# A change to a kernel

A Trainium2 kernel in Tile. Each change is traced through the code before it is run; then its result is given, and at the end why.

## The inputs

From the reference program:

~~~python
kernel_name = 'mk_adaln_ffn_d4_seqx_r4_0d8495'
~~~

The reference program's inputs, by name, type and shape:

~~~text
x: float32 [2, 1024, 256]
cond_1024: float32 [2, 256]
mask_SxS_bk0: bool [1024, 1024]
L0_cond_weight: float32 [256, 256]
L0_ffn_gate_w: float32 [256, 32]
L0_ffn_shared_gate_w: float32 [256, 512]
L0_ffn_shared_up_w: float32 [256, 512]
L0_ffn_shared_down_w: float32 [512, 256]
L0_ffn_routed_gate_w: float32 [32, 256, 512]
L0_ffn_routed_up_w: float32 [32, 256, 512]
L0_ffn_routed_down_w: float32 [32, 512, 256]
L1_cond_Wq: float32 [256, 256]
L1_cond_Wk: float32 [256, 256]
L1_cond_Wv: float32 [256, 256]
L1_cond_Wt: float32 [256, 256]
L1_cond_Wo: float32 [256, 256]
L1_ffn_sim_matrix: float32 [256, 16]
L1_ffn_gates: float32 [16]
L1_ffn_q_proj: float32 [16, 256, 128]
L1_ffn_k_proj: float32 [16, 256, 128]
L1_ffn_v_proj: float32 [16, 256, 128]
L1_ffn_o_proj: float32 [16, 128, 256]
L2_cond_W_router: float32 [8, 512]
L2_cond_router_bias: float32 [8]
L2_cond_s_w1: float32 [2, 512, 256]
L2_cond_s_w3: float32 [2, 512, 256]
L2_cond_s_w2: float32 [2, 256, 512]
L2_cond_r_w1: float32 [8, 256, 256]
L2_cond_r_w2: float32 [8, 256, 256]
L2_ffn_gate_W: float32 [8, 256]
L2_ffn_w1_e: float32 [8, 256, 1024]
L2_ffn_w3_e: float32 [8, 256, 1024]
L2_ffn_w2_e: float32 [8, 1024, 256]
L2_ffn_w1_s: float32 [8, 256, 128]
L2_ffn_w3_s: float32 [8, 256, 128]
L2_ffn_w2_s: float32 [8, 128, 256]
L3_cond_router_W: float32 [512, 8]
L3_cond_router_bias: float32 [8]
L3_cond_w1: float32 [256, 512]
L3_cond_w3: float32 [256, 512]
L3_cond_w2: float32 [512, 256]
L3_cond_W1e: float32 [8, 256, 256]
L3_cond_W2e: float32 [8, 256, 256]
L3_ffn_Wg: float32 [256, 16]
L3_ffn_W1: float32 [16, 256, 512]
L3_ffn_b1: float32 [16, 512]
L3_ffn_W2: float32 [16, 512, 256]
L3_ffn_b2: float32 [16, 256]
~~~

## The kernel

This version passes the check below. Parts that the changes do not touch are left out, as marked.

~~~python
from contextlib import ExitStack
from itertools import chain
import concourse.bass as bass
import concourse.tile as tile
from concourse import mybir
from concourse._compat import with_exitstack
from concourse.masks import make_identity
F32 = mybir.dt.float32
I32 = mybir.dt.int32
U32 = mybir.dt.uint32
U8 = mybir.dt.uint8
BF16 = mybir.dt.bfloat16
# ... lines 13 to 17 left out
P = 128
D = 256
DR = D + 2
# ... lines 21 to 31 left out
class Ring:
    def __init__(self, t, n):
        self.t, self.n, self.i, self.held = t, n, 0, set()
    def take(self, m=1, hold=None):
        while self.i + m > self.n or self.held & set(range(self.i, self.i + m)):
            self.i = self.i + 1 if self.i + m < self.n else 0
        i, self.i = self.i, self.i + m
        if hold is not None:
# ... lines 40 to 48 left out
    def tile(self, shape, dtype, name, tag):
        i = self.c.get(tag, 0)
        self.c[tag] = i + 1
        j = 2 * ("ew1", "ew3", "ew2").index(tag) + i % 2
        ap = self.t[:, j * 2048:(j + 1) * 2048]
        if dtype != F32:
            ap = ap.bitcast(dtype)
        if len(shape) == 3:
            ap = ap.rearrange("p (a b) -> p a b", b=shape[2])
        return ap
# ... lines 59 to 62 left out
def _consts(k):
# ... lines 64 to 68 left out
    k.before = cp.tile([P, P], F32, name="before")
# ... lines 70 to 94 left out
    k.part = cp.tile([P, 3], F32, name="part")
    nc.vector.tensor_single_scalar(k.part[:, 1:2], k.tok[:, 0:1], 64.0, ALU.is_ge)
    nc.vector.tensor_single_scalar(k.part[:, 2:3], k.tok[:, 0:1], 96.0, ALU.is_ge)
    nc.vector.tensor_scalar(k.part[:, 0:1], k.part[:, 1:2], -1.0, 1.0, ALU.mult, ALU.add)
    nc.vector.tensor_sub(k.part[:, 1:2], k.part[:, 1:2], k.part[:, 2:3])
# ... lines 100 to 161 left out
def _ranks(k, psum, M, cum, E, name, ref):
    R = psum.tile([P, E, NT], F32, name=name + "_R", tag="mm")
    cnt = psum.tile([P, E], F32, name=name + "_cnt", tag="mm")
    mm = k.nc.tensor.matmul
    for i in (mm(cnt, k.ones, cum[:, :, NT], start=True, stop=True),
              mm(R, k.before, M, start=True, stop=False),
              mm(R, k.ones, cum[:, :, 0:NT], start=False, stop=True)):
        if ref is not None:
            _behind(k, i, ref)
    return R, cnt, i
def _route(k, pool, got, oh, E, T, nslots, first, most, name):
    nc = k.nc
    R, cnt, _ = got
# ... lines 175 to 195 left out
    of = pool.tile([P, nslots], F32, name=name + "_of", tag="r_of")
    nc.vector.tensor_reduce(of, done, AX.X, ALU.add)
    nc.vector.tensor_scalar_min(of, of, float(E - 1))
    ef = pool.tile([1, nslots], F32, name=name + "_ef", tag="r_ef")
    sk = pool.tile([1, nslots], F32, name=name + "_sk", tag="r_sk")
    nc.vector.tensor_tensor(sk[:, 1:], of[0:1, 1:], of[0:1, 0:nslots - 1], ALU.is_equal)
# ... lines 202 to 204 left out
    nc.vector.scalar_tensor_tensor(ef, sk, 64.0, of[0:1, :], ALU.mult, ALU.add)
# ... lines 206 to 210 left out
    return rows, made[1], eid, of, used
def _route_mixed(k, pool, got, E, nslots, nm, fresh, name):
    nc, T = k.nc, P
    R, cnt, _ = got
# ... lines 215 to 266 left out
    of = pool.tile([P, nslots + nm], F32, name=name + "_of2")
# ... lines 268 to 270 left out
    nc.vector.tensor_reduce(of[:, 0:nslots], done, AX.X, ALU.add)
    nc.vector.tensor_scalar_min(of[:, 0:nslots], of[:, 0:nslots], float(E - 1))
    ef = pool.tile([1, nslots], F32, name=name + "_ef", tag="r_ef")
    sk = pool.tile([1, nslots], F32, name=name + "_sk", tag="r_sk")
    nc.vector.tensor_tensor(sk[:, 2:], of[0:1, 2:nslots], of[0:1, 0:nslots - 2], ALU.is_equal)
    for a in fresh:
        nc.vector.memset(sk[:, a:a + 2], 0.0)
    nc.vector.scalar_tensor_tensor(ef, sk, 64.0, of[0:1, 0:nslots], ALU.mult, ALU.add)
# ... lines 279 to 296 left out
    nc.vector.tensor_tensor(mx, mx, _bc(k.part, 1, [P, nm, 3]), ALU.mult)
    nc.vector.tensor_reduce(of[:, nslots:], mx, AX.X, ALU.add)
    return pos, eid, of, used, mid
# ... lines 300 to 311 left out
class Rows:
    def __init__(self, k, ap, zero):
        self.k, self.ap, self.n = k, ap, 0
        self.old, self.new, self.read = [], [], [i.ins.name for i in zero]
    def begin(self):
        self.n += 1
        self.old, self.new, self.read = self.read, [], []
    def scatter(self, rows, idx, ref=None, **end):
# ... lines 320 to 322 left out
        group = "%s%d" % (self.ap.tensor.name, self.n)
        k.tc.declare_no_dep(i.ins, group=group, reason="rows of their own")
        k.tc.add_to_no_dep_group(group, i.ins)
        _after(k, i, self.old)
        if ref is not None:
# ... lines 328 to 332 left out
    def load(self, dst, src, by=None):
        i = (by or self.k.nc.sync).dma_start(dst, src)
        _after(self.k, i, self.new)
        self.read.append(i.ins.name)
        return i
class Lead:
# ... lines 339 to 346 left out
    def reached(self, kind, mm):
        self.count[kind] += 1
        self.last = None
        while self.at and self.at[0] == (kind, self.count[kind]):
# ... lines 351 to 356 left out
    def send(self, *ref):
        for _ in range(min(self.per, len(self.sends))):
# ... lines 359 to 368 left out
    def finish(self):
        while self.sends:
# ... lines 371 to 380 left out
def _token_major(k, psum, src, t, ref=None):
    ps = psum.tile([P, 2, P], F32, name="ps_tm", tag="t", bufs=2)
    for c in range(2):
        i = k.nc.tensor.transpose(ps[:, c, :], src[:, c, t * P:(t + 1) * P], k.ident)
        if ref is not None:
            _behind(k, i, ref)
    return ps.rearrange("p c d -> p (c d)")
def _channel_major(k, psum, rows, ref=None, made=None, pairs=False):
    ps = psum.tile([P, 2, P], F32, name="ps_cm", tag="t", bufs=2)
    for c in range(2):
        i = k.nc.tensor.transpose(ps[:, c, :], rows[:, c::2] if pairs else rows[:, c * P:(c + 1) * P], k.ident)
        if ref is not None:
            _behind(k, i, ref)
        if made is not None:
# ... lines 395 to 407 left out
def _layer0(k):
    nc, A, XT, HT, Xt, Ht = k.nc, k.A, k.XT, k.HT, k.Xt, k.Ht
    E, F, T, NOV = 32, 512, P, 21
    C = 96
    NS = E * C // T
    xbuf, ybuf = k.xbuf, k.ybuf
# ... lines 414 to 426 left out
    ws = [[None] * 3 for _ in range(E)]
    kinds = [("L0_r1", F), ("L0_r3", F), ("L0_r2", D)]
    todo = [(e, j) for e in range(E) for j in range(3)]
    def ahead(free, ref=None):
        while todo and 3 * todo[0][0] + todo[0][1] - len(units) < free:
# ... lines 432 to 435 left out
            if ref is not None:
                _behind(k, sent[-1], ref)
    with ExitStack() as ctx:
# ... lines 439 to 442 left out
        for _ in range(4):
# ... lines 444 to 457 left out
        k.x = Rows(k, xbuf, [_zero_rows(k, xbuf[0:NS * T, :], k.zeros)])
# ... lines 459 to 525 left out
        for i in range(NS):
            if i < 18 and i % 2 == 1:
                next(mask)
            lo, cols = i * T, []
            while lo < (i + 1) * T:
                e = lo // C
                n = 64 if i % 3 == 1 else 32
                cols.append((slice(lo - i * T, lo - i * T + n), ws[e]))
                lo += n
# ... lines 535 to 539 left out
        assert next(pre, pre) is pre and not todo
# ... lines 541 to 552 left out
    def slots_over():
# ... lines 554 to 558 left out
        read = k.x.read
        k.x.read = k.x.read + k.x.new + [_zero_rows(k, xbuf[NS * T:, :], zero).ins.name]
# ... lines 561 to 566 left out
        def more(lo):
            if lo < NOV:
                with k.tc.If(n > lo):
                    over = Series(k, slots, range(NS + lo, NS + lo + 3))
                    for i in range(lo, lo + 3):
# ... lines 572 to 574 left out
                    more(lo + 3)
        more(0)
        k.x.read = read + k.x.read
        k.ring.i, k.ring.held = free[0], set(free[1])
    def rest(clear=False):
        c = Combine(k, pool, psum, rows, Xt, XT, [0, 0] + [4] * 8, 2, 4)
        for tb in range(2, NB):
            step = c.hook(tb)
            def hook(f, mul, mm):
                if tb == 2 and f == 0:
                    _layer1_loads(k, mul)
                if clear and tb == 2 and f == 1:
# ... lines 587 to 589 left out
                    k.x.read.append(_zero_rows(k, xbuf[NS * T:, :], zero).ins.name)
# ... lines 591 to 600 left out
    with k.tc.If(rare > 0, label='rare') as cmp:
# ... lines 602 to 605 left out
        with k.tc.If(differ > 0) as cmp1:
# ... lines 607 to 609 left out
            with tc_pool(k, "l2aps", 2, PSUM) as psum:
                for _ in _ahead(k, psum):
# ... lines 612 to 620 left out
def _route_static(k, pool, keep, psum, ixf, E, C, nov, name, ref):
# ... lines 622 to 634 left out
    R = psum.tile([P, E, NT], F32, name=name + "_R", tag="mm")
# ... lines 636 to 682 left out
def _router_biases(k, psum, stage):
    for n in ("L2_wr", "L3_wr"):
# ... lines 685 to 690 left out
        yield
# ... lines 692 to 710 left out
def _mask_rows(k, pp, pool, psum, muls):
# ... lines 712 to 720 left out
    for i in range(8):
        mm = pool.tile([P, S], U8, name="l1_mm", bufs=2)
        nc.sync.dma_start(mm, A["mask"][i * P:(i + 1) * P])
        yield
        to = any_ if i == 0 else ne
# ... lines 726 to 737 left out
    yield
# ... lines 739 to 743 left out
def _layer1_pre(k, pp, psum, stage):
    nc, w = k.nc, k.w1
    with ExitStack() as ctx:
        pool = ctx.enter_context(tc_pool(k, "l1pr", 1))
        nat = {}
        for n in ("q", "k"):
            nat[n] = (pool if n == "q" else pp).tile([P, 2, D], F32, name="l1_nat" + n,
                                                     tag="l1_big" if n == "q" else "l1_natk")
            for d in range(2):
# ... lines 753 to 756 left out
                yield
# ... lines 758 to 766 left out
        yield
# ... lines 768 to 780 left out
        yield
# ... lines 782 to 787 left out
        yield
# ... lines 789 to 807 left out
def _ahead(k, psum):
    for f, to in enumerate(_ahead_pieces(k)):
        for W, x in zip(k.l2, to):
            ps = psum.tile([P, TB], F32, name="l2_pa", tag="o", bufs=2)
            for c in range(2):
# ... lines 813 to 816 left out
                yield i
def _layer1_add(k):
    nc, (_, row) = k.nc, _layer1_sums(k)
# ... lines 820 to 823 left out
def _layer1_one(k, psum, last):
# ... lines 825 to 828 left out
    def pe(i):
        nonlocal last
        if last is not None:
# ... lines 832 to 834 left out
    def fill(n=1):
        nonlocal last
        for _ in range(n):
            i = next(ahead, None)
            if i is not None:
                pe(i)
            elif last is not None:
                last = _warm(k, psum, last, 2, tag="o", bufs=2)
    with ExitStack() as ctx:
# ... lines 844 to 1065 left out
        for g in range(NB):
            for c in range(2):
                x, by, one = XT[:, c, g * TB:(g + 1) * TB], col[:, c, g // 2:g // 2 + 1], c == 1 and g < 3
                if one:
                    i = nc.scalar.activation(x, x, AF.Identity, bias=by)
                else:
                    i = nc.vector.tensor_scalar_add(x, x, by)
# ... lines 1073 to 1075 left out
        W1, W3, _ = k.l2
# ... lines 1077 to 1093 left out
        assert next(ahead, None) is None
# ... lines 1095 to 1222 left out
def _layer1_ffn(k):
# ... lines 1224 to 1240 left out
    with outer:
# ... lines 1242 to 1287 left out
        with tc_pool(k, "l1qps", 2, PSUM) as psum, tc_pool(k, "l1q", 2) as pool:
            for tb in range(NB):
                cols = slice(tb * TB, (tb + 1) * TB)
                pq = {n: psum.tile([P, TB], F32, name="p_" + n) for n in "qkv"}
                for e in range(E):
                    sp = _spread(k, psum, rwT, E, e, tb)
                    xs = pool.tile([P, 2, TB], F32, name="l1_xs", bufs=2)
                    nc.vector.tensor_tensor(xs, HT[:, :, cols], _bc(sp, 1, [P, 2, TB]), ALU.mult)
                    for n in "qkv":
                        for c in range(2):
                            nc.tensor.matmul(pq[n], wt[n][:, e, c, :], xs[:, c, :],
# ... lines 1299 to 1355 left out
def _logits(*args, **how):
    for _ in _logits_parts(*args, **how):
        pass
def _logits_parts(k, psum, pool, src, w, E, name, dst, func=None, bias=None, at=None):
# ... lines 1360 to 1368 left out
    if func is None:
# ... lines 1370 to 1375 left out
    yield
# ... lines 1377 to 1388 left out
def _warm(k, psum, ref, n, **tile):
    ps = psum.tile([P, TB], F32, name="warm", **(tile or {"tag": "mm"}))
    for _ in range(n):
# ... lines 1392 to 1396 left out
def _shared(k, pool, psum, X, tb, W1, W3, W2, nf, hook=None, mid=None, between=None):
# ... lines 1398 to 1401 left out
    def end(f, a, mul, ref):
        for g in range(4):
# ... lines 1404 to 1406 left out
            if ref is not None:
# ... lines 1408 to 1411 left out
    for f in range(nf):
# ... lines 1413 to 1415 left out
        for ps, W in ((pg, W1), (pu, W3)):
            for c in range(2):
                mm = nc.tensor.matmul(ps, W[:, c, f * P:(f + 1) * P], X[:, c, cols],
                                      start=c == 0, stop=c == 1)
                if ref is not None:
                    _behind(k, mm, ref)
            if ps is pg and between:
# ... lines 1423 to 1464 left out
def _back(k, psum, src, dst, t, ref=None):
    ps = psum.tile([P, 2, P], F32, name="ps_bk", tag="t", bufs=2)
    for c in range(2):
        i = k.nc.tensor.transpose(ps[:, c, :], src[:, t, c * P:(c + 1) * P], k.ident)
        if ref is not None:
# ... lines 1470 to 1472 left out
class Combine:
# ... lines 1474 to 1477 left out
    def add(self, t, ref=None):
        k, d = self.k, self.dst[:, t, :]
        y = self.pool.tile([P, D], F32, name="yg", tag="xs", bufs=4)
        _gather(k, y, k.ybuf[0:k.yrows, :], self.rows[:, t:t + 1])
        i = k.nc.vector.tensor_add(d, d, y)
        if ref is not None:
# ... lines 1484 to 1502 left out
def _name_rows(k, rows, ixf, base):
    k.nc.vector.tensor_scalar_add(rows[:, :, D], k.tok2, float(base))
    k.nc.vector.tensor_copy(rows[:, :, D + 1], ixf[:, :, 0])
class Tokens:
    def __init__(self, k, pool, psum, gate, dst, dstT, nf, next=None):
        self.k, self.pool, self.psum, self.gate = k, pool, psum, gate
        self.dst, self.dstT, self.next = dst, dstT, next
        self.h = self.added = self.put = self.there = 0
        self.done = None
        self.mul = None
        self.by = [0, 0, 1, 3, 4, 6, 7, 9, 10, 12, 13, 15, 16, 16, 16, 16] if nf == 8 else \
                  [0, 0, 2, 4, 6, 8, 10, 12]
    def add(self, t, ref=None):
        k, d = self.k, self.dst[:, t, :]
        y = self.pool.tile([P, 2, D], F32, name="yt", bufs=5)
        self.load = k.t.load(y, k.tbuf[2 * t * P:2 * (t + 1) * P, :].rearrange("(p n) d -> p n d", n=2))
        for n in range(2):
            g = self.gate[n][:, t:t + 1]
            if n == 0 and t >= self.there:
                i = k.nc.vector.tensor_scalar_mul(d, y[:, n, :], g)
            else:
                i = k.nc.vector.scalar_tensor_tensor(d, y[:, n, :], g, d, ALU.mult, ALU.add)
            if ref is not None:
                _behind(k, i, ref)
        self.added = t + 1
    def back(self, t, ref=None):
        _back(self.k, self.psum, self.dst, self.dstT, t, ref)
        self.put = t + 1
    def hook(self, f, mul, mm):
        h, self.h = self.h, self.h + 1
        mul = self.mul = mul or self.mul
        old = self.added
        for t in range(self.added, self.by[h]):
            self.add(t, mul)
        for t in range(self.put, min(old, self.there if self.done is None else self.done)):
            self.back(t, mm)
        if self.next:
            self.next.at(h, mul, mm)
    def pair(self):
        for t in range(self.added, min(self.added + 2, NT)):
            self.add(t)
        for t in range(self.put, self.added):
            self.back(t)
    def finish(self):
        while self.put < NT:
            self.pair()
def _expert_load(k, eid, i, to, E, always=False, only=range(3)):
    nc = k.nc
    e = nc.sync.value_load(eid[0:1, i:i + 1], min_val=0, max_val=E)
    new = {} if always else {"cond": e < E}
    e = nc.s_assert_within(e, 0, E - 1, skip_runtime_bounds_check_because="at E the load is skipped")
    for n, (t, a) in enumerate(to):
        if n not in only:
            continue
        form = "o (p c) f -> p (o c) f" if n + 1 < len(to) else "o (c p) f -> p (o c) f"
        nc.sync.dma_start(t, a[bass.ds(e, 1)].rearrange(form, p=P), **new)
    return [t for t, _ in to]
def _runs(most, n):
    at = [0]
    for j in range(n):
        at.append(at[-1] + (most - at[-1]) // (n - j) + ((most - at[-1]) % (n - j) > 0))
    return [range(a, b) for a, b in zip(at, at[1:])]
class Slots:
    def __init__(self, k, pool, psum, of=None, base=0, ref=None, blocks=True, room=(), aside=False):
        self.k, self.pool, self.psum, self.of, self.base, self.ref = k, pool, psum, of, base, ref
        self.xs, self.group, self.blocks, self.room, self.held = {}, {}, blocks, list(room), []
        self.most = room[0].shape[1] // D if room else 2
        self.aside = aside
        if of is not None:
            n = of.shape[1]
            self.meta = k.rp.tile([P, n, 2], F32, name="xm", tag="xm")
            self.dst = k.rp.tile([P, n], U32, name="sdst", tag="sdst")
    def plan(self, ids, rows):
        at, todo, left = {i: n for n, i in enumerate(ids)}, [], sorted(ids)
        while left:
            n = 1
            if self.blocks and left[0] not in rows:
                while n < self.most and left[n:n + 1] == [left[0] + n] and left[n] not in rows:
                    n += 1
            g, left = left[0:n], left[n:]
# ... lines 1583 to 1588 stand in the diff
        self.loaded = self.k.x.load(t, src, by and self.k.nc.scalar)
        if by or self.ref is not None:
            _behind(self.k, self.loaded, by or self.ref)
    def loads(self, todo):
        k = self.k
        for _, last, g in todo:
# ... lines 1595 to 1604 stand in the diff
                    yield
                    self.next = None
                self.held.append(last)
                self.room.append(self.room.pop(0))
                t = self.room[-1].rearrange("p (g b k) -> p g b k", b=4, k=64)
            else:
                t = self.pool.tile([P, 2, 4, 64], F32, name="xq", tag="yt", bufs=5)
# ... lines 1612 to 1619 stand in the diff
    def fetch(self, i):
        while i not in self.xs and i in self.group:
            next(self.flow)
    def more(self, n, at):
        for _ in range(n):
            if self.next is None or self.next < at:
                next(self.flow, None)
    def rows(self, i, made):
        k, nc, pool = self.k, self.k.nc, self.pool
        self.fetch(i)
        xs, (g, blocks) = self.xs.pop(i), self.group.pop(i)
        xT = pool.tile([P, 2, P], F32, name="xsT", bufs=3)
        if blocks:
            turned = nc.vector.transpose(xT.rearrange("p c (b s) -> p c b s", b=4),
                                         xs.rearrange("p b (r c) -> p c b r", c=2))
            at = self.meta[:, g[0]:g[-1] + 1] if self.of is not None else None
        else:
            turned = nc.vector.tensor_copy(xT, _channel_major(k, self.psum, xs[:, 0:D], made=made, pairs=self.blocks))
            at = xs[:, D:].unsqueeze(1) if self.of is not None else None
        if at is not None and i == g[0]:
            cols = slice(g[0], g[-1] + 1)
            new = self.meta[:, cols, 1]
            j = nc.vector.tensor_tensor(new, at[:, :, 1], self.of[:, cols], ALU.not_equal)
            _behind(k, j, turned)
            j = nc.vector.scalar_tensor_tensor(self.dst[:, cols], at[:, :, 0], -float(self.base), new,
                                               ALU.add, ALU.add)
            _behind(k, j, turned)
        return xT
    def put(self, i, y):
        if self.of is None:
            self.k.nc.scalar.dma_start(self.k.ybuf[i * P:(i + 1) * P, :], y)
        else:
            self.k.t.scatter(y, self.dst[:, i:i + 1], bounds_check=2 * N - 1, oob_is_err=False)
class Series:
    def __init__(self, k, slots, ids, rows=0, first=2, pace=0):
        self.k, self.slots, self.ids, self.pace = k, slots, list(ids), pace
        self.xT, self.last, self.old, self.soon = {}, None, None, False
        slots.plan(ids, self.ids[:rows])
        for n in range(first):
            self.fetch(n)
        self.turn(0)
    def stage(self, insts):
        for i in insts:
            if self.last is not None:
                _behind(self.k, i, self.last)
        self.last = (insts or [self.last])[-1]
    def fetch(self, n):
        if n < len(self.ids):
            self.slots.fetch(self.ids[n])
    def turn(self, n):
        if n < len(self.ids):
            made, i = [], self.ids[n]
            self.xT[i] = self.slots.rows(i, made)
            self.stage(made)
    def slot(self, i, products, weights, soon=False, then=None):
        n = self.ids.index(i)
        self.fetch(n + 2)
        self.turn(n + 1)
        if self.soon:
            self.close()
        self.soon = soon
        p = products(self.xT.pop(i), *weights())
        if not self.pace:
            self.fetch(n + 3)
        self.stage(next(p))
# ... lines 1685 to 1693 stand in the diff
            self.stage(part)
            self.part = part
            part = next(p)
        self.old = i, p
    def close(self):
        if self.old:
            i, p = self.old
            self.stage(next(p))
            self.slots.put(i, next(p))
            self.old = None
def _gelu_products(k, pool, psum):
    nc = k.nc
    def products(xT, R1, R2):
        ph = psum.tile([P, 2, P], F32, name="cph", tag="mm")
        made = [nc.tensor.matmul(ph[:, f, :], R1[:, c, f * P:(f + 1) * P], xT[:, c, :], start=c == 0,
                                 stop=c == 1) for f in range(2) for c in range(2)]
        h = pool.tile([P, 2, P], F32, name="ch", tag="sg")
        k.freed = nc.scalar.activation(h, ph, AF.Gelu)
        yield made
        yield None
        po = psum.tile([P, D], F32, name="cpo", tag="o", bufs=2)
        made = [nc.tensor.matmul(po, h[:, f, :], R2[:, f, :], start=f == 0, stop=f == 1) for f in range(2)]
        y = pool.tile([P, D], F32, name="ys", bufs=4)
        nc.vector.tensor_copy(y, po)
        yield made
        yield y
    return products
def _ffn_products(k, pool, psum, nh):
    nc = k.nc
    def products(xT, W1, W3, W2):
        a = pool.tile([P, 4 * nh, P], F32, name="fa")
        for f0 in range(0, 4 * nh, 4):
            pg = psum.tile([P, 4, P], F32, name="fpg", tag="mm")
            pu = psum.tile([P, 4, P], F32, name="fpu", tag="mm")
            made = [nc.tensor.matmul(ps[:, j, :], W[:, c, (f0 + j) * P:(f0 + j + 1) * P], xT[:, c, :],
                                     start=c == 0, stop=c == 1)
                    for ps, W in ((pg, W1), (pu, W3)) for j in range(4) for c in range(2)]
            sg = pool.tile([P, 4, P], F32, name="fsg", tag="sg")
            nc.scalar.activation(sg, pg, AF.Silu)
            nc.vector.tensor_mul(a[:, f0:f0 + 4, :], sg, pu)
            yield made
        yield None
        po = psum.tile([P, D], F32, name="fpo", tag="o", bufs=2)
        made = [nc.tensor.matmul(po, a[:, f, :], W2[:, f, :], start=f == 0, stop=f == 4 * nh - 1)
                for f in range(4 * nh)]
        y = pool.tile([P, D], F32, name="ys", bufs=4)
        nc.scalar.copy(y, po)
        yield made
        yield y
    return products
def _mixed_products(k, pool, psum):
    nc, F = k.nc, 512
    cols = [slice(q * 32, (q + 1) * 32) for q in range(4)]
    def products(xT, *ws):
        by = list(zip(cols, (ws[0], ws[0], ws[1], ws[2])))
        aT = pool.tile([P, 8, P], F32, name="maT", tag="fa")
        a = []
        def turn(h):
            pt = psum.tile([P, 4, P], F32, name="mpt", tag="mm")
            made = [nc.tensor.transpose(pt[:, f, :], a[h][:, f * P:(f + 1) * P], k.ident) for f in range(4)]
            nc.vector.tensor_copy(aT[:, 4 * h:4 * h + 2], pt[:, 0:2])
            nc.scalar.copy(aT[:, 4 * h + 2:4 * h + 4], pt[:, 2:4])
            return made
        sg = []
        for j in range(2):
            made = []
            for h in range(2):
                ps = psum.tile([P, F], F32, name=("mpg", "mpu")[j], tag="mm")
                made += [nc.tensor.matmul(ps[r, :], xT[:, c, r], w[j][:, c, h * F:(h + 1) * F], start=c == 0,
                                          stop=c == 1, skip_group_check=True) for c in range(2) for r, w in by]
                if j == 0:
                    sg.append(pool.tile([P, F], F32, name="msg", tag="sg"))
                    nc.scalar.activation(sg[h], ps, AF.Silu)
                else:
                    a.append(pool.tile([P, F], F32, name="ma", tag="sa"))
                    nc.vector.tensor_mul(a[h], sg[h], ps)
            yield made
        yield turn(0)
        yield None
        made = turn(1)
        po = psum.tile([P, D], F32, name="mpo", tag="o", bufs=2)
        made += [nc.tensor.matmul(po[r, :], aT[:, f, r], w[2][:, f, :], start=f == 0, stop=f == 7,
                                  skip_group_check=True) for f in range(8) for r, w in by]
        y = pool.tile([P, D], F32, name="ys", bufs=4)
        nc.scalar.copy(y, po)
        yield made
        yield y
    return products
class Split:
# ... lines 1783 to 1786 left out
    def stage(self, insts):
        for i in insts:
            if self.last is not None:
# ... lines 1790 to 1833 left out
    def rows(self, i):
        if i >= self.hi:
            return
        for n in range(i, min(i + 3 if i else 4, self.hi)):
            self.slots.fetch(n)
# ... lines 1839 to 1841 left out
    def finish(self):
        self.end(*self.old)
def _cond_moe(k, name, wr, bias, W1, W3, W2, nf, hold, R1, R2, gate_mult, final, lead, most, next=None):
    nc, A, XT, HT, Xt, Ht = k.nc, k.A, k.XT, k.HT, k.Xt, k.Ht
    rp, pool, psum = k.rp, k.pool, k.psum
    E, T, NS = 8, P, 39
    base = 0 if next else 8192
    w, rb = k.small[wr], k.small[bias]
    runs = _runs(most, 4)
    sets = []
    for i in range(4):
        r = k.ring.take(1, hold).rearrange("p (n c f) -> p n c f", n=2, f=D)
        sets.append([(r[:, 0], A[R1]), (r[:, 1], A[R2])])
    def routing(lead_):
        s = rp.tile([P, NT, E], F32, name=name + "_s", tag="s")
        yield from _logits_parts(k, psum, rp, XT, w, E, name, s, AF.Sigmoid, k.small[wr, "b"], lead_)
        sel = rp.tile([P, NT, E], F32, name=name + "_sel", tag="lg")
        nc.vector.tensor_tensor(sel, s, _bc(rb, 1, [P, NT, E]), ALU.add)
        _, ixf = _top(nc, rp, sel, E, name)
        _name_rows(k, k.Xr, ixf, base)
        oh = [_by_expert(k, rp, ixf, n, E, name + "_oh%d" % n, "oh%d" % n) for n in range(2)]
        M, cum = _running(k, rp, oh, E, name)
        yield
        got = _ranks(k, psum, M, cum, E, name, lead_.mm)
        lead_.last = got[2]
        rows, made, eid, of, used = _route(k, rp, got, oh, E, T, NS, [r[0] for r in runs], most, name)
        k.x.begin()
        lead_.sends = k.x.paced(k.Xr, rows)
        se = s.rearrange("p t e -> p e t")
        _behind(k, nc.vector.tensor_mul(M, M, se), made)
        den = rp.tile([P, NT], F32, name=name + "_den", tag="den")
        nc.vector.tensor_reduce(den, M.rearrange("p e t -> p t e"), AX.X, ALU.add)
        big = rp.tile([P, NT], F32, name=name + "_big", tag="big")
        nc.vector.tensor_single_scalar(big, den, 1e-9, ALU.is_gt)
        nc.vector.tensor_scalar_add(den, den, 1e-9)
        nc.vector.reciprocal(den, den)
        nc.vector.tensor_mul(den, den, big)
        nc.vector.tensor_scalar(big, big, -0.5, 0.5, ALU.mult, ALU.add)
        gate = []
        for n in range(2):
            nc.vector.tensor_mul(oh[n], oh[n], se)
            g = rp.tile([P, NT], F32, name=name + "_g%d" % n, tag="g%d" % n)
            nc.vector.tensor_reduce(g, oh[n].rearrange("p e t -> p t e"), AX.X, ALU.add)
            nc.vector.tensor_mul(g, g, den)
            nc.vector.tensor_add(g, g, big)
            nc.vector.tensor_scalar_mul(g, g, gate_mult * final)
            gate.append(g)
        lead_.made = gate, eid, of, used
    def shared(tb, hook=None, mid=None, added=lambda: False, between=None):
        if nf == 8 and tb == 0:
            po = _shared_first(k, pool, psum, XT, W1, W3, W2, hook)
        else:
            po = _shared(k, pool, psum, XT, tb, W1, W3, W2, nf, hook, mid, between)
        for i in range(2):
            t = tb * 4 + i * 2
            if added():
                nc.vector.scalar_tensor_tensor(Ht[:, t:t + 2, :], po[i], final, Ht[:, t:t + 2, :],
                                               ALU.mult, ALU.add)
            else:
                k.freed = nc.scalar.activation(Ht[:, t:t + 2, :], po[i], AF.Copy, scale=final)
    lead_ = Lead(k, routing, [("end", 1), ("end", 1), ("end", 7)], 2) if nf == 8 else \
        Lead(k, routing, [("mid", 1), ("between", 2), ("between", 4)], 4)
    def hook(f, mul, mm):
        if k.late and lead_.n >= 6:
            k.late.pop(0)(mul)
        lead_.hook(f, mul, mm)
        if next and lead_.n == 4:
            next.base()
    for tb in range(lead):
        shared(tb, hook, lead_.mid, between=lead_.between)
    gate, eid, of, used = lead_.finish()
    k.t.begin()
    by = Slots(k, pool, psum, of, base, room=[X[:, c, 3 * D * j:3 * D * (j + 1)] for X in (HT, XT)
                                              for c in range(2) for j in range(2)], aside=True)
    def slots(runs):
        ids = [(r[n], j, n == 0 or len(runs) == 1) for n in range(len(runs[0])) for j, r in enumerate(runs) if n < len(r)]
        made = {}
        def load(n):
            if n < len(ids):
                i, j, new = ids[n]
# ... lines 1922 to 1928 stand in the diff
    used = nc.values_load(used[0:1, 0:1], min_val=0, max_val=NS)
    slots(runs)
    with k.tc.If(used > most):
        slots([range(most, NS)])
    if next:
        next.begin()
    c = Tokens(k, pool, psum, gate, Ht, HT, nf, next)
    for tb in range(lead, NB):
        c.there = tb * 4
        shared(tb, c.hook, c.hook, lambda: c.added >= tb * 4 + 4)
    c.there = NT
    k.ring.drop(hold)
    if next:
        next.finish(c)
    else:
        c.finish()
def _shared_pieces(k, F, hold):
    m = F // 512
    W1, W3 = (k.ring.take(m, hold).rearrange("p (c f) -> p c f", f=F) for _ in range(2))
    return W1, W3, k.ring.take(m, hold).rearrange("p (c f) -> p c f", f=D)
def _shared_loads(k, ws, *names):
    for w, n in zip(ws, names):
        _wload(k.nc, w, k.A[n])
def _shared_weights(k, n1, n3, n2, F, hold):
    ws = _shared_pieces(k, F, hold)
    _shared_loads(k, ws, n1, n3, n2)
    return *ws, F // P
def _layer2_cond(k):
    _cond_moe(k, "l2c", "L2_wr", "L2_rb", *k.l2, 8, k.l2hold, "L2_r1", "L2_r2", 2.0, 0.125, 3, 35)
def _layer2_ffn(k):
    nc, A, XT, HT, Xt, Ht = k.nc, k.A, k.XT, k.HT, k.Xt, k.Ht
    rp, pool, psum = k.rp, k.pool, k.psum
    E, F, NS, NM, base = 8, 1024, 39, 2, 4096
    MOST = 31
    hold = []
    shw = _shared_weights(k, "L2_w1s", "L2_w3s", "L2_w2s", F, hold)
    gw = k.small["L2_gw"]
    sets = []
    for i in range(2):
        W1, W3 = (k.ring.take(2, hold).rearrange("p (c f) -> p c f", f=F) for _ in range(2))
        W2 = k.ring.take(2, hold).rearrange("p (c f) -> p c f", f=D)
        sets.append([(W1, A["L2_w1"]), (W3, A["L2_w3"]), (W2, A["L2_w2"])])
    sets.append([(XT[:, 0, :].rearrange("p (c f) -> p c f", f=F), A["L2_w1"]),
                 (XT[:, 1, :].rearrange("p (c f) -> p c f", f=F), A["L2_w3"]),
                 (k.acc[:, 0:2048].rearrange("p (c f) -> p c f", f=D), A["L2_w2"])])
    def routing(lead):
        lg = rp.tile([P, NT, E], F32, name="l2f_lg", tag="lg")
        yield from _logits_parts(k, psum, rp, HT, gw, E, "l2f", lg, at=lead)
        m8, ixf = _top(nc, rp, lg, E, "l2f")
        _name_rows(k, k.Hr, ixf, base)
        oh = [_by_expert(k, rp, ixf, n, E, "l2f_oh%d" % n, "oh%d" % n) for n in range(2)]
        M, cum = _running(k, rp, oh, E, "l2f")
        yield
        got = _ranks(k, psum, M, cum, E, "l2f", lead.mm)
        lead.last = got[2]
        pos, eid, of, used, mid = _route_mixed(k, rp, got, E, NS, NM, (0, MOST - 1), "l2f")
        rows = [_rows_of(k, rp, oh[n], pos, E, "l2f_rows%d" % n, "rows%d" % n)[0] for n in range(2)]
        k.x.begin()
        lead.sends = k.x.paced(k.Hr, rows)
        nc.vector.tensor_tensor(lg, lg, m8[:, :, 0:1].to_broadcast([P, NT, E]), ALU.subtract)
        nc.scalar.activation(lg, lg, AF.Exp)
        z = rp.tile([P, NT], F32, name="l2f_z", tag="den")
        nc.vector.tensor_reduce(z, lg, AX.X, ALU.add)
        nc.vector.reciprocal(z, z)
        nc.vector.tensor_scalar_mul(z, z, 0.5)
        gate = []
        for n in range(2):
            nc.vector.tensor_mul(oh[n], oh[n], lg.rearrange("p t e -> p e t"))
            g = rp.tile([P, NT], F32, name="l2f_g%d" % n, tag="g%d" % n)
            nc.vector.tensor_reduce(g, oh[n].rearrange("p e t -> p t e"), AX.X, ALU.add)
            nc.vector.tensor_mul(g, g, z)
            gate.append(g)
        lead.made = gate, eid, of, used, mid
    def shared(tb, hook=None, mid=None, between=None):
        po = _shared(k, pool, psum, HT, tb, *shw, hook, mid, between)
        for i in range(2):
            t = tb * 4 + i * 2
            nc.vector.scalar_tensor_tensor(Xt[:, t:t + 2, :], po[i], 1.0 / 16.0, Xt[:, t:t + 2, :],
                                           ALU.mult, ALU.add)
    lead = Lead(k, routing, [("end", 2), ("between", 4), ("end", 4)], 2)
    for tb in range(3):
        shared(tb, lead.hook, lead.mid, lead.between)
    gate, eid, of, used, mid = lead.finish()
    k.t.begin()
    by = Slots(k, pool, psum, of, base)
    def weights(i):
        if i < 2:
# ... lines 2016 to 2020 left out
            return [t for t, _ in sets[i]]
        to = sets[i % 2] if i < MOST - 1 else sets[(i + 1) % 2]
        return _expert_load(k, eid, i, to, E, i in (0, 1, MOST - 1, MOST))
    def mixed(m, *to):
        return [_expert_load(k, mid, 3 * m + q, sets[j], E) for q, j in enumerate(to) if j is not None]
    def slots(ids):
        series = Series(k, by, ids, 1 if ids[0] == NS else 0)
        for n, i in enumerate(ids):
            if i == NS:
                series.slot(i, _mixed_products(k, pool, psum), lambda: mixed(0, 0, 1, 2), True)
            elif i > NS:
                series.slot(i, _mixed_products(k, pool, psum), lambda: [ahead[0], *mixed(1, None, 0, 1)],
                            True)
            else:
                series.slot(i, _ffn_products(k, pool, psum, 2), lambda: weights(i))
            if i == 8:
                ahead = mixed(1, 2)
            if i == MOST - 1:
                with k.tc.issue_after(series.part[len(series.part) // 2].ins):
                    k.tc.mark_branch_hint_location('l2f', 'LikelyTaken', [mybir.EngineType.PE])
        series.close()
# ... lines 2042 to 2053 left out
class Last:
    E, F = 16, 512
    K, PARTS = P, 32
    def __init__(self, k):
# ... lines 2058 to 2071 left out
        self.ids = rp.tile([P, NT, 2, E], BF16, name="l3f_ids")
# ... lines 2073 to 2076 left out
    def weights(self, ref=None):
        k = self.k
        while len(self.w) < self.E and k.ring.n - len(k.ring.held) >= 2:
            hold = []
            W1, W2 = (k.ring.take(1, hold).rearrange("p (c f) -> p c f", f=f) for f in (self.F, D))
            for w, n in ((W1, "L3_W1"), (W2, "L3_W2")):
                i = _wload(k.nc, w, k.A[n][len(self.w)])
                if ref is not None:
# ... lines 2085 to 2115 left out
    def chunk(self, b):
# ... lines 2117 to 2120 left out
        def behind(i, ref):
            if ref is not None:
# ... lines 2123 to 2152 left out
        def rows(mul, mm):
# ... lines 2154 to 2164 left out
            made = nc.vector.tensor_tensor(to[2], _bc(r, 2, [P, 8, 2]), to[1], ALU.subtract)
# ... lines 2166 to 2178 left out
            of = [(k.one16, cum), (k.not16, oet)]
            if b:
                of.append((k.one16, self.cum[:, 0, :, 7:8].to_broadcast([P, E, 8])))
            for n, (x, y) in enumerate(of):
                i = nc.tensor.matmul(ps, x, y, start=n == 0, stop=n + 1 == len(of), skip_group_check=True)
# ... lines 2184 to 2187 left out
            i = nc.vector.tensor_tensor(self.ids[:, ts], _bc(oh, 2, [P, 8, 2, E]),
                                    _bc(self.where[:, ts], 3, [P, 8, 2, E]), ALU.mult)
            behind(i, made)
        def beats(q, t):
            def unit(mul, mm):
                lo = max(t * P, q * TB)
                own = t >= 4 * q
                n = (q + 1) * TB - lo
# ... lines 2196 to 2203 left out
                w = pool.tile([P, TB], BF16, name="l3f_b", tag="xs", bufs=4)
# ... lines 2205 to 2224 left out
    def finish(self, c):
# ... lines 2226 to 2240 left out
        for e in range(E):
            i = nc.sync.dma_start(self.b2[:, e, :], k.A["L3_b2"][e:e + 1].to_broadcast([P, D]))
            _behind(k, i, c.load)
        self.weights(c.load)
# ... lines 2245 to 2253 left out
        def index(h, ref):
            for j in range(4):
                i = nc.tensor.matmul(ps, A[h][:, j], self.ids[:, 4 * h + j], start=h == 0 and j == 0,
                                     stop=h == 3 and j == 3, skip_group_check=True)
                if ref is not None:
# ... lines 2259 to 2278 left out
        for t in range(NT):
            i = nc.tensor.matmul(ps[0:32], B[:, t], self.ids[:, t], start=t == 0, stop=t == NT - 1,
# ... lines 2281 to 2297 left out
        both = [k.pool.tile([P, 2, D], F32, name="yt", bufs=5) for _ in range(2)]
# ... lines 2299 to 2319 left out
    def run(self):
        k, nc, E, F = self.k, self.k.nc, self.E, self.F
        pool, psum, b1 = k.pool, k.psum, k.small["L3_b1"]
        X = k.HT.rearrange("p c n -> p (c n)").rearrange("p (b f) -> p b f", f=2 * D)
# ... lines 2324 to 2326 left out
        def fetch(n):
            if n < len(order):
                i = order[n]
                at[i] = X[:, (n + 4) % 8, :]
                _gather(k, at[i], k.hx, self.src[i])
        def end(i, po, b2):
# ... lines 2333 to 2338 left out
            k.tc.declare_no_dep(s.ins, group="out", reason="rows of their own")
            k.tc.add_to_no_dep_group("out", s.ins)
            _after(k, s, self.outs)
        def slot(e, xT):
            W1, W2, _ = self.w[e]
# ... lines 2344 to 2358 left out
        def group(i, xT):
# ... lines 2360 to 2383 left out
        for n in range(5):
            fetch(n)
        for n, i in enumerate(order):
# ... lines 2387 to 2394 left out
            else:
                end(i, group(i - E, xT), self.b2g[i - E])
# ... lines 2397 to 2399 left out
            fetch(n + 5)
# ... lines 2401 to 2404 left out
def tc_pool(k, name, bufs, space=None):
    if space is None:
# ... lines 2407 to 2409 left out
def kernel_body(ctx: ExitStack, tc: tile.TileContext, A, out):
# ... lines 2411 to 2413 left out
    k.cp = ctx.enter_context(tc.tile_pool(name="const", bufs=1))
# ... lines 2415 to 2429 left out
    dp = ctx.enter_context(tc.tile_pool(name="rows", bufs=1, space=DRAM))
    k.xbuf = dp.tile([47 * P, DR], F32, name="xbuf")
# ... lines 2432 to 2437 left out
    k.rp = ctx.enter_context(tc.tile_pool(name="route", bufs=1))
# ... lines 2439 to 2500 left out
def kernel(**inputs):
# ... lines 2502 to 2508 left out
    for name, a in _arrays({n: _np.asarray(v) for n, v in inputs.items()}).items():
# ... lines 2510 to 2517 left out
~~~

## The check

Each version is built for the chip and then run in the instruction-level simulator with its race detector on. The run must end, and the outputs must be finite and agree with the reference within bounds. A version can fail by a data race, a semaphore race, a deadlock, NaN or inf, wrong values, a read of memory that it has not written, or a refusal by the build. The simulator fills memory that was never written with NaN and refuses most reads of bytes that still belong to an earlier tile. Tile gives a tile its slot at its first write; tiles of one tag take their slots in the order in which the code first writes them, while other ready work may be reordered; a deadlock over slots is found when the kernel is built.

## Change 1, to the kernel above

~~~diff
--- before.py
+++ after.py
@@ -1583,6 +1583,14 @@
             for i in g:
                 self.group[i] = g, self.blocks and g[0] not in rows
             todo.append((at[g[0]], max(at[i] for i in g), g))
+        self.part, grouped = {}, [i for i in sorted(ids) if self.group[i][1]]
+        while grouped:
+            n = 1
+            while n < 9 and grouped[n:n + 1] == [grouped[0] + n]:
+                n += 1
+            for i in grouped[0:n]:
+                self.part[i] = grouped[0], grouped[0] + n
+            grouped = grouped[n:]
         self.flow, self.next = self.loads(sorted(todo)), None
     def load(self, t, src, aside=False):
         by = self.k.freed if aside and self.aside else None
@@ -1595,10 +1603,17 @@
             lo, n = g[0], len(g)
             if not self.group[lo][1]:
                 d = D if self.of is None else DR
-                self.xs[lo] = self.pool.tile([P, d], F32, name="xs", bufs=4)
-                self.load(self.xs[lo], k.xbuf[lo * P:(lo + 1) * P, 0:d], len(self.xs) > 2)
+                if len(self.xs) < 4 or not self.room:
+                    self.xs[lo] = self.pool.tile([P, d], F32, name="xs", bufs=4)
+                else:
+                    self.xs[lo] = self.pool.tile([P, 2 * D], F32, name="xq", tag="yt", bufs=5)[:, 0:d]
+                self.load(self.xs[lo], k.xbuf[lo * P:(lo + 1) * P, 0:d], len(self.xs) in (3, 4, 7, 8))
                 yield
                 continue
+            if self.of is not None and lo in self.part:
+                a, b = self.part[lo]
+                self.part = {i: r for i, r in self.part.items() if r != (a, b)}
+                self.load(self.meta[:, a:b], k.xbuf[a * P:b * P, D:].rearrange("(i p) d -> p i d", p=P), True)
             if self.room:
                 if len(self.held) >= len(self.room):
                     self.next = self.held.pop(0)
@@ -1612,8 +1627,8 @@
             for q in range(4):
                 self.load(t[32 * q:32 * q + 32, 0:n].rearrange("p g b k -> p (g b) k"),
                           k.xbuf[lo * P:(lo + n) * P, 64 * q:64 * q + 64].rearrange("(b s) k -> s b k", s=32))
-                yield
-            self.load(self.meta[:, lo:lo + n], k.xbuf[lo * P:(lo + n) * P, D:].rearrange("(i p) d -> p i d", p=P), True)
+                if q < 3:
+                    yield
             for j, i in enumerate(g):
                 self.xs[i] = t[:, j]
             yield
@@ -1685,9 +1700,7 @@
         self.close()
         if then:
             then()
-        if self.pace and n < 3:
-            self.fetch(n + 5)
-        elif self.pace:
+        if self.pace:
             self.slots.more(self.pace, n)
         part = next(p)
         while part is not None:
@@ -1922,7 +1935,7 @@
                 made[n] = _expert_load(k, eid, i, sets[n % 4], E, new)
         for n in range(4):
             load(n)
-        series = Series(k, by, [i for i, _, _ in ids], *((4, 5, 2) if len(runs) == 4 else (0, 2, 2)))
+        series = Series(k, by, [i for i, _, _ in ids], *((8, 8, 2) if len(runs) == 4 else (0, 2, 2)))
         for n, (i, _, _) in enumerate(ids):
             series.slot(i, _gelu_products(k, pool, psum), lambda: made.pop(n), then=n and (lambda: load(n + 3)))
         series.close()
~~~

### Trace

1. Hunks in order.
 - `plan`: adds `self.part`, mapping each block slot to a run of at most 9 consecutive ids.
 - `loads`, row branch: the fifth and later waiting row tiles come from tag `"yt"` (`[P, 2*D]` cut to `0:d`) when there is a `room`. The choice of queue and order edge changes to lengths 3, 4, 7, 8.
 - `loads`, block branch: one DMA fills `self.meta[:, a:b]` for a whole part, at the first group whose `lo` is in it.
 - `loads`, tail: the per-group DMA into `self.meta[:, lo:lo + n]` is removed, and one yield with it.
 - `Series.slot`: `fetch(n + 5)` for n < 3 goes; only `more(self.pace, n)` stays.
 - `_cond_moe`: rows, first, pace go from (4, 5, 2) to (8, 8, 2).

2. Name check. `Series.slot` sets `self.part = part`, and `plan` sets `self.part` too. The first is on a `Series`, the second on a `Slots`, so neither overwrites the other. `loads` is a generator started after `plan` has filled the map.

3. `_cond_moe`, most = 35. `_runs(35, 4)` gives 0-8, 9-17, 18-26, 27-34. The ids begin 0, 9, 18, 27, 1, 10, 19, 28, so these eight are rows. `room[0].shape[1] // D` is 3, so the block groups are [2,3,4], [5,6,7], [8], [11,12,13], [14,15,16], [17], [20,21,22], [23,24,25], [26], [29,30,31], [32,33,34]. The parts are (2,9), (11,18), (20,27), (29,35). Every group lies inside one part, and the earliest group of each part (lo = 2, 11, 20, 29) triggers the load of that part. Thus `rows(8)` finds column 8 loaded by the group at lo = 2. Row slots need no load into `meta`, because `at = xs[:, D:]` there.

4. Row tiles in that layer. The eight fetches precede `turn(0)`, so `len(self.xs)` is 0 to 3 for the first four (tag `xs`, 4 buffers) and 4 to 7 for the next four (tag `yt`, 5 buffers). Four of five `yt` slots are taken, and none waits for a later release during the prologue. The slice `[:, 0:258]` fits 512 columns, the transpose reads `xs[:, 0:D]`, and the meta view is columns 256-257, all filled by the load. With `room` present, block groups use HT and XT regions rather than `yt`. No slot shortage appears in these lines.

5. Does dropping `fetch(n + 5)` leave a slot without its load? `slot` still calls `self.fetch(n + 2)` before `turn(n + 1)`, and `rows` calls `self.fetch(i)`. `fetch` drives the flow until `i` is in `xs`. `self.xs[i] = t[:, j]` comes after the fourth quarter load, so dropping the yield after q = 3 cannot expose a half-issued group.

6. Overflow call `slots([range(most, NS)])`: ids 35-38, no rows, groups [35,36,37] and [38], one part (35,39). Column 38 is loaded with the first group. That is consistent.

7. `Slots` is also used by `_layer2_ffn`: `by = Slots(k, pool, psum, of, base)`. Here `room=()`, so `self.most` is 2, `blocks` is true and `of` is given. `Series(k, by, ids, 1 if ids[0] == NS else 0)` makes at most slot 39 a row. The exact id lists are left out, but the loop tests `i == 8`, `i == MOST - 1` and `i > NS`, and `weights` alternates `sets[i % 2]` below 30, which points to a list running through the low slots.

8. Question: do the parts respect the pairs there? `plan` walks `sorted(ids)`: groups [0,1], [2,3], [4,5], [6,7], [8,9], [10,11]. The part loop runs `while n < 9 and grouped[n:n + 1] == [grouped[0] + n]`, stopping at n = 9, so the first part is ids 0-8, (0, 9), and the next is (9, 18). Group [8,9] straddles the boundary.

9. Trace of the meta loads. At lo = 0, `lo in self.part` holds, `meta[:, 0:9]` is loaded, and ids 0-8 are filtered out of `self.part`. At lo = 2, 4, 6 nothing is loaded. At lo = 8, id 8 is no longer a key, so nothing is loaded; column 9 belongs to key 9, which is not the `lo`. Only at lo = 10 does `a, b = 9, 18` fill column 9.

10. Who reads column 9 first? `rows(8)` has `i == g[0]`, with `at = self.meta[:, g[0]:g[-1] + 1]`, that is `meta[:, 8:10]`. Both Vector instructions read it: `at[:, :, 1]` against `self.of`, then `at[:, :, 0]`. The removed line used to fill exactly `lo:lo + n` = 8:10 before this.

11. Could the group at lo = 10 be fetched before `rows(8)`? For ids 39, 0, 1, ..., slot 8 has index 9. In `slot(7)` (n = 8): `fetch(10)` asks for id 9, already in `xs` with its group; `turn(9)` runs `rows(8)`. `fetch(n + 3)` = index 11 = id 10 is called only afterwards. No `pace` is given, so `more` does not advance the flow. An order with 10 before 8 is contradicted by `sk`, which compares a slot with the slot two before and marks a repeated expert with 64.0, so 10 relies on the set that 8 left. The load of column 9 is therefore issued after its read, and cannot be a source for it.

12. What are the bytes? `self.meta` is a fresh `k.rp.tile` with tag `xm`, made per `Slots`, and only these loads, and `new` in `rows` for its own group's columns, write it. Column 9 is unwritten in this tile: either never-written memory or bytes of an earlier tile. The next straddles follow the same rule: part (9,18) ends between 17 and 18, where the pairs [16,17] and [18,19] align, while (18,27) ends inside [26,27].

13. Weighing. The layer with three-slot groups is sound in its printed lines. The two-slot layer reads `meta` column 9 before any write, whatever the engine timing, since program order itself has the read first. The remaining uncertainty is the omitted id list. The forecast is a refused read of unwritten or stale bytes at `rows(8)` of `_layer2_ffn`, ahead of any wrong scatter address that it would cause.

Verdict before the run: it reads memory that it has not written, or goes out of bounds (chance of passing: 5 in 100).

### Result

The version read memory that it had not written, or went out of bounds.

~~~text
RuntimeError: Attempt to read data for sbuf tensor xm_11591 (id: 1394) accessed memory that's potentially conflicting with
  - xm_9476 (line 1573, id: 1143)
~~~

## Trying a fix

Steps 8 to 10 found it: nine-wide parts split pairs, so `rows(8)` reads column 9 too early. The reader is `xm_11591` (id 1394), a `self.meta` tile; line 1573 and id 1143 belong to the earlier `xm_9476`. Parts must hold whole groups: eight columns for pairs.

~~~diff
--- before.py
+++ after.py
@@ -1587,5 +1587,5 @@
         while grouped:
             n = 1
-            while n < 9 and grouped[n:n + 1] == [grouped[0] + n]:
+            while n < 9 // self.most * self.most and grouped[n:n + 1] == [grouped[0] + n]:
                 n += 1
             for i in grouped[0:n]:
~~~

Groups and parts restart at the same gaps, so parts of 8 (`most` 2) or 9 (`most` 3) end on group boundaries. The first group of each part then loads every column its `rows` will read. The printed `_cond_moe` is unchanged, and ids 35 to 38 stay one part. The remaining risk is an order or `yt` slot fault in unprinted lines that the refused read hid. Chance of passing: 88 in 100.

The patched version passed the check.

The run confirms that parts ending on group boundaries pass; the patched version was not run on a chip. It cures the fault: `meta` columns are loaded before their read. Pairs give up the ninth column of a part; three-slot parts are as before. `xm_11591` is the tile that was read, not the reader. The patch changes no part where `most` is 3, so its pass places the fault in parts of pairs; of the printed calls of `Slots`, only the one in `_layer2_ffn` has pairs. That the refused read was the one in `rows(8)` there is only likely: the message names no instruction, and the id lists are left out.

## Why change 1 failed

The rule comes from the code: every `meta` column of a group must be loaded before `rows` reads `at = self.meta[:, g[0]:g[-1] + 1]`. The per-group load of `lo:lo + n` protected these lines before the change.

A chip would be harmed too (not run): `self.dst` for column 9 is computed once, from stale bytes, and then steers the scatter.

The trace in hindsight. The forecast of the trace was right, and by the real cause; steps 8 to 10 decided it. Recounted: in the three-slot layer the runs end at 9, 18, 27, 35 and the parts are (2, 9), (11, 18), (20, 27), (29, 35). In the two-slot layer, if its list runs through 27, part (18, 27) also splits [26, 27].

Steps 7 and 11 rested on the left-out id lists of `_layer2_ffn`; step 11's remark on `sk` is an inference. If the list runs upward from 0, the order holds with or without a leading 39: id 10 is fetched only after `rows(8)`. The result settles step 12's alternative: the bytes belonged to an earlier `xm` tile. The patched version passed, so the check found no second fault behind this one.

To carry over. When a load made per group is merged into larger runs with a fixed length cap, check for every group size in use (here 3 with `room`, 2 without) whether the cap can fall inside a group. Where it can, the run that holds the rest of the group must still be loaded before the group is read.
